# A change to a kernel

A Trainium2 kernel in raw Bass. Each change is traced through the code before it is run; then its result is given, and at the end why.

## The inputs

From the reference program:

~~~python
kernel_name = 'mk_decoder_postln_d1_seqx_r8_3b9038'
~~~

The reference program's inputs, by name, type and shape:

~~~text
x: float32 [4, 256, 256]
itok_BxS_13_99985: int32 [4, 256]
ctx_2048: float32 [4, 256, 256]
L0_attn_Wq: float32 [64, 256]
L0_attn_Wk: float32 [64, 256]
L0_attn_Wv: float32 [256, 256]
L0_attn_Wo: float32 [256, 256]
L0_ffn_Wr: float32 [256, 4]
L0_ffn_br: float32 [4]
L0_ffn_Wg: float32 [4, 256, 1024]
L0_ffn_Wu: float32 [4, 256, 1024]
L0_ffn_Wd: float32 [4, 1024, 256]
~~~

## The kernel

This version passes the check below. Parts that the changes do not touch are left out, as marked.

~~~python
from contextlib import ExitStack
import numpy as np
import concourse.bass as bass
from concourse import mybir
ALU = mybir.AluOpType
ACT = mybir.ActivationFunctionType
AX = mybir.AxisListType
F32 = mybir.dt.float32
F32R = mybir.dt.float32r
BF16 = mybir.dt.bfloat16
I32 = mybir.dt.int32
P = 128
D = 256
DK = D // P
BATCH, SEQ = 4, 256
TOKENS = BATCH * SEQ
CHUNKS = TOKENS // P
RANK = 64
E = 4
# ... lines 20 to 23 left out
FQ = F // NQ
T = (TOKENS + E * (P - 1)) // P
EPS = 1e-5
FAR = float(1 << 20)
LOG, TOK, ROW = D, D + E, 264
# ... lines 29 to 32 left out
PIECE = 512
GU = DK * 2 * FQ
CHUNK = GU + (FQ // P) * D
SLOTS = 3
CW = E + D + E
EARLY = 3
LATE = T - EARLY
SORTED = BATCH - 1
ROUTED = 7
WHOLE1 = -(-(TOKENS - E * (P - 1)) // P)
BLOCKS = E * CHUNKS
# ... lines 44 to 47 left out
def route_kernel(nc, aw, xT_in, x_in, ids_in, wr_in, br_in, ctx_in, ctxn_in, wffn_in, out):
    scr1 = nc.dram_tensor("x1_sorted", (T * P, ROW), F32).ap()
    scr2 = nc.dram_tensor("x2_sorted", (BLOCKS2 * P, ROW), F32).ap()
    with ExitStack() as ctx:
        def sb(name, shape, dt=F32):
            return ctx.enter_context(nc.sbuf_tensor(name, shape, dt))
        def sem(name):
            return ctx.enter_context(nc.semaphore(name))
        w_hi = sb("w_hi", [P, 2 * E * CHUNK], F32R)
        w_lo = sb("w_lo", [P, 2 * E * CHUNK], F32R)
        xr = sb("xr", [P, T * 2 * D], F32R)
        hT = sb("hT", [P, 2, 2, FQ], F32R)
        stage = sb("stage", [P, SLOTS, CHUNK])
        arena = sb("arena", [P, 7936])
        rows = sb("rows", [P, T, ROW])
        buf = sb("buf", [P, T, ROW])
        gate = sb("gate", [P, 2, FQ])
        hid = sb("hid", [P, 2, FQ])
        ones_f = sb("ones_f", [P, P])
# ... lines 67 to 78 left out
        ids = sb("ids", [P, CHUNKS], I32)
# ... lines 80 to 83 left out
        begins = sb("begins", [P, E, CHUNKS])
        ends = sb("ends", [P, E, CHUNKS])
        expert_of = sb("expert_of", [P, BLOCKS])
        expert_from = sb("expert_from", [P, E - 1])
        tile_no1 = sb("tile_no1", [P, T])
        ones32 = sb("ones32", [P, 3 * BLOCKS])
        prio = sb("prio", [P, E])
        mhalf = sb("mhalf", [P, T])
        idf = sb("idf", [P, CHUNKS])
        ge1 = sb("ge1", [P, E + 1, CHUNKS])
        m1 = sb("m1", [P, CHUNKS, E], BF16)
        m1cum = sb("m1cum", [P, CHUNKS + 1, E], BF16)
        pos1 = sb("pos1", [P, CHUNKS, E])
        key1 = sb("key1", [P, CHUNKS])
        moved = sb("moved", [P, CHUNKS])
        slot1 = sb("slot1", [P, CHUNKS], I32)
# ... lines 100 to 106 left out
        whole = sb("whole", [P, BLOCKS])
        nth = sb("nth", [P, BLOCKS])
        flags = sb("flags", [P, 3, BLOCKS])
        count3 = sb("count3", [P, 3, BLOCKS])
        slot_of = sb("slot_of", [P, BLOCKS])
        shift = sb("shift", [P, BLOCKS + 1])
        step_of = sb("step_of", [P, BLOCKS])
        block_no = sb("block_no", [P, T])
        past = sb("past", [P, T, E - 1])
        expert = sb("expert", [P, T])
        off1 = sb("off1", [P, T], I32)
# ... lines 118 to 124 left out
        mv = sb("mv", [P, 2, 2, 2])
        rstd = sb("rstd", [P, 2, 2])
# ... lines 127 to 130 left out
        lsum = sb("lsum", [P, T])
        topw = sb("topw", [P, T])
        reach = rows[:, T - 3, 0:CHUNKS * BLOCKS].rearrange("p (c j) -> p c j", c=CHUNKS)
        has_slot = rows[:, T - 2:T, :].rearrange("p t c -> p (t c)")[:, 0:T * BLOCKS].rearrange("p (t j) -> p t j", t=T)
# ... lines 135 to 150 left out
        is_slot = arena[:, T * D:T * D + T * BLOCKS].rearrange("p (t j) -> p t j", t=T)
        HALF = E * CHUNK
        CTXN, CTX = E * DK * D, E * DK * CW
        phase2 = w_hi[:, HALF + CTXN:HALF + CTXN + CTX + 4 * D].bitcast(F32)
# ... lines 155 to 158 left out
        ctxn = w_hi[:, HALF:HALF + CTXN].bitcast(F32).rearrange("p (e k f) -> p e k f", e=E, k=DK)
# ... lines 160 to 162 left out
        bank = [ctx.enter_context(nc.psum_tensor(f"bank{i}", [P, 512], F32)) for i in range(8)]
        pQK, pZ, pS, pT, pR1, pW = bank[0], bank[1], bank[2:4], bank[4], bank[6], bank[7]
        pO = [bank[5], bank[7]]
        pX, pG, pH, pY = [bank[0], bank[7]], [bank[1], bank[5]], bank[2], [bank[3], bank[4]]
        pR = bank[6][:, 0:(T + 2) * (E + 1)].rearrange("p (t e) -> p t e", e=E + 1)
        pWrSum, pBr, pM = bank[5][:, 0:E], bank[5][:, 8:8 + E], pR1[:, 160:160 + E * DK * E]
        pMT = [bank[0][0:E, :], bank[1][0:E, :]]
        fX = [bank[0], bank[7]]
        fA, fH, fY = [bank[1], bank[5]], [bank[2], bank[6]], [bank[3], bank[4]]
# ... lines 172 to 178 stand in the diff
        consts = sem("consts")
        pad_ready = sem("pad_ready")
        wvo_done, wvo_copied = sem("wvo_done"), sem("wvo_copied")
        m1_ready, r1_done, route1 = sem("m1_ready"), sem("r1_done"), sem("route1")
        qk_done, z_done, s_done, t_done, o_done = (sem(n) for n in ("qk_done", "z_done", "s_done", "t_done", "o_done"))
        qk_copied, z_copied, exp_done, aT_copied = (sem(n) for n in ("qk_copied", "z_copied", "exp_done", "aT_copied"))
        negmax_ready, o_read = sem("negmax_ready"), sem("o_read")
        var_ready, rstd_ready, row_ready = sem("var_ready"), sem("rstd_ready"), sem("row_ready")
        split_hi, split_lo, split_lo_dve = sem("split_hi"), sem("split_lo"), sem("split_lo_dve")
        dve_step = sem("dve_step")
        x_done, xhi_done, xlo_done, g_done = (sem(n) for n in ("x_done", "xhi_done", "xlo_done", "g_done"))
        silu_done, h_done, ht_done, hhi_done, hlo_done = (
            sem(n) for n in ("silu_done", "h_done", "ht_done", "hhi_done", "hlo_done"))
        y_done, y_read = sem("y_done"), sem("y_read")
        d_ctxn = sem("d_ctxn")
        br_done, wrc_ready, m_done, router = (
            sem(n) for n in ("br_done", "wrc_ready", "m_done", "router"))
        mT_done, mT_copied = sem("mT_done"), sem("mT_copied")
        aggr_ready, x1_copied, h1_copied = sem("aggr_ready"), sem("x1_copied"), sem("h1_copied")
        aggr2_ready, rstd2_ready = sem("aggr2_ready"), sem("rstd2_ready")
        pool_step, valid_step, valid_ready = sem("pool_step"), sem("valid_step"), sem("valid_ready")
        y_evicted = sem("y_evicted")
        nrs_ready, shift2_ready = sem("nrs_ready"), sem("shift2_ready")
        x2_ready, nmr_ready = sem("x2_ready"), sem("nmr_ready")
        mask_ready, r_done, slot_ready = (sem(n) for n in ("mask_ready", "r_done", "slot_ready"))
# ... lines 204 to 231 stand in the diff
            a = q * Q_PIECES + sum(share[:t])
            return range(a, a + share[t])
        CONSTS = 23
        items = [(q, t) for q in range(NQ) for t in range(T)]
        block = ctx.enter_context(nc.Block())
        @block.sync
# ... lines 238 to 246 stand in the diff
            sp.dma_start(xT[:, :, SEQ:], xT_rows[:, :, SEQ:]).then_inc(d_xT, 16)
            load_chunk(0)
            sp.dma_start(buf[:, 0:CHUNKS, 0:D], x_in.rearrange("p (c d) -> p c d", c=CHUNKS)).then_inc(d_x, 16)
            sp.wait_ge(pad_ready, 1)
            sp.dma_start(scr1[WHOLE1 * P:T * P, :].rearrange("(p r) c -> p r c", p=P),
                         padrow[:].unsqueeze(1).broadcast_to([P, T - WHOLE1, ROW])).then_inc(d_init1, 16)
            load_chunk(1)
# ... lines 254 to 260 stand in the diff
            def sorted_rows(t):
                sp.dma_start(rows[:, t, :], scr1[t * P:(t + 1) * P, :]).then_inc(d_rows[t], 16)
            sp.wait_ge(d_scat1[0], 16 * 2 * SORTED)
            for t in range(EARLY):
                sorted_rows(t)
            sp.wait_ge(d_scat1[1], 16 * (CHUNKS - 2 * SORTED))
            for t in range(EARLY, T):
                sorted_rows(t)
            sp.dma_start(pads2[:, HALF2:BLOCKS2, :],
                         padrow[:].unsqueeze(1).broadcast_to([P, BLOCKS2 - HALF2, ROW])).then_inc(d_init2, 16)
            for n in range(E, E + SLOTS):
                load_chunk(n)
            def first_row(t):
                return sp.value_load(row2[0:1, t:t + 1], min_val=0, max_val=(BLOCKS2 - 1) * P)
            def routed_row(t, r):
                sp.dma_start(rows[:, t, :], scr2[bass.ds(r, P), :]).then_inc(d_rows[t], 16)
            sp.wait_ge(row_table, 1)
            r = [first_row(t) for t in range(EARLY)]
            sp.wait_ge(d_scat2[0], 16 * ROUTED)
            for t in range(EARLY):
                routed_row(t, r[t])
            sp.wait_ge(row_table, 2)
            r = {t: first_row(t) for t in range(EARLY, EARLY + 2)}
            sp.wait_ge(d_scat2[1], 16 * (T - ROUTED))
# ... lines 285 to 288 left out
            for n in range(E + SLOTS, NQ * E):
                load_chunk(n)
            sp.wait_ge(d_out, 16 * T)
        @block.gpsimd
        def _(pool):
# ... lines 294 to 303 left out
            const(g.memset(ones_f[:], 1.0))
            const(g.memset(ones32[:], 1.0))
            const(g.memset(shift[:, 0:1], 0.0))
            const(g.memset(mhalf[:], -0.5))
            const(g.memset(lw[:], 0.5))
            const(g.memset(buf[:, :, LOG:ROW], 0.0))
            const(g.iota(tile_no[:], pattern=[[1, T]], base=0, channel_multiplier=0,
                         allow_small_or_imprecise_dtypes=True))
            const(g.iota(tile_no1[:], pattern=[[1, T]], base=1, channel_multiplier=0,
                         allow_small_or_imprecise_dtypes=True))
            const(g.iota(begins[:], pattern=[[REGION, E], [P, CHUNKS]], base=0, channel_multiplier=0,
                         allow_small_or_imprecise_dtypes=True))
            const(g.iota(ends[:], pattern=[[REGION, E], [P, CHUNKS]], base=P, channel_multiplier=0,
                         allow_small_or_imprecise_dtypes=True))
            const(g.iota(expert_of[:].rearrange("p (e c) -> p e c", e=E), pattern=[[1, E], [0, CHUNKS]], base=0,
                         channel_multiplier=0, allow_small_or_imprecise_dtypes=True))
            const(g.iota(expert_from[:], pattern=[[CHUNKS, E - 1]], base=CHUNKS, channel_multiplier=0,
# ... lines 321 to 327 left out
            g.memset(padrow[:, TOK:TOK + 1], FAR).then_inc(pad_ready, 1)
            const(g.affine_select(out=ident[:], in_=ident[:], compare_op=ALU.is_equal, fill=0.0, base=0,
                                  pattern=[[-1, P]], channel_multiplier=1))
            const(g.affine_select(out=below[:], in_=below[:], compare_op=ALU.is_gt, fill=0.0, base=0,
                                  pattern=[[1, P]], channel_multiplier=-1))
            const(g.iota(buf[:, 0:CHUNKS, TOK], pattern=[[P, CHUNKS]], base=0, channel_multiplier=1,
                         allow_small_or_imprecise_dtypes=True))
            assert const.n == CONSTS
            def split(k):
# ... lines 337 to 370 stand in the diff
                g.tensor_copy(buf[:, :, TOK], rows[:, :, TOK]).then_inc(valid_step, 1)
                g.tensor_scalar(out=valid[:], in0=rows[:, :, TOK], scalar1=float(TOKENS), scalar2=None,
                                op0=ALU.is_lt).then_inc(valid_step, 1)
                pool.wait_ge(valid_step, 2)
                g.tensor_tensor(out=prio2[:], in0=prio[:].unsqueeze(1).broadcast_to([P, T, E]),
                                in1=valid[:].unsqueeze(2).broadcast_to([P, T, E]), op=ALU.mult).then_inc(valid_ready, 1)
            def root2(n):
                a, b = GROUPS[n]
                pool.wait_ge(aggr2_ready, n + 1)
                g.tensor_scalar(out=ve2[:, a:b], in0=mv2[:, a:b, 1], scalar1=EPS, scalar2=None,
                                op0=ALU.add).then_inc(pool_step, 1)
                pool.wait_ge(pool_step, n + 1)
                g.tensor_tensor(out=rstd2[:, a:b], in0=ve2[:, a:b], in1=mhalf[:, a:b],
                                op=ALU.pow).then_inc(rstd2_ready, 1)
            def scatter2(t):
                pool.wait_ge(slot_ready, GROUP_OF[t] + 1)
                pool.wait_ge(x2_ready, t + 1)
                g.indirect_dma_start(out=scr2, out_offset=bass.IndirectOffsetOnAxis(ap=slot2[:, t:t + 1], axis=0),
                                     in_=buf[:, t, :], in_offset=None, bounds_check=E * REGION - 1,
# ... lines 390 to 396 left out
            root2(2)
            for t in range(3, ROUTED):
                scatter2(t)
            root2(3)
            root2(4)
            for t in range(ROUTED, T):
                scatter2(t)
            for q in range(NQ):
                for t in range(T):
# ... lines 406 to 415 stand in the diff
                                     oob_is_err=False).then_inc(d_out, 16)
        @block.tensor
        def _(pe):
            mm, tr = nc.tensor.matmul, nc.tensor.transpose
            def split_mm(dst, xhi, xlo, whi, wlo, start, stop):
                mm(dst, xhi, whi, start=start, stop=False)
                mm(dst, xhi, wlo, start=False, stop=False)
                return mm(dst, xlo, whi, start=False, stop=stop)
            idle_rhs = ones[:].unsqueeze(1).broadcast_to([P, 4, P])
            def idle_products(n):
                for _ in range(n):
                    mm(bank[2][:, :].rearrange("p (a b) -> p a b", a=4), ones[:], idle_rhs, start=True, stop=True)
            def qk_of(b):
                if b >= 1:
                    pe.wait_ge(qk_copied, 2 * b)
                for k in range(DK):
                    last = mm(pQK[:, 0:SEQ], wqk[:, k, :], xT[:, k, b * SEQ:(b + 1) * SEQ],
                              start=k == 0, stop=k == DK - 1)
                last.then_inc(qk_done, 1)
# ... lines 435 to 440 left out
            for d in range(DK):
                for k in range(DK):
                    last = mm(pW[:, d * D:(d + 1) * D], wv[:, k, d * P:(d + 1) * P], woT[:, k, :],
                              start=k == 0, stop=k == DK - 1)
            last.then_inc(wvo_done, 1)
            pe.wait_ge(consts, CONSTS)
            pe.wait_ge(m1_ready, CHUNKS)
            R1 = pR1[:, 0:CHUNKS * E]
            mm(R1, below[:], m1[:].rearrange("p c e -> p (c e)"), start=True, stop=False)
            mm(R1, ones[:], m1cum[:, 0:CHUNKS, :].rearrange("p c e -> p (c e)"), start=False, stop=True)
            mm(pR1[:, 64:64 + E], ones[:], m1cum[:, CHUNKS, :], start=True, stop=True)
            mm(pR1[:, 72:72 + E], ones[:], m1cum[:, 2 * SORTED, :], start=True, stop=True).then_inc(r1_done, 1)
            pe.wait_ge(d_wr, 32)
            for k in range(DK):
                mm(pWrSum, ones_f[:], wr[:, k, :], start=k == 0, stop=k == DK - 1)
            mm(pBr, one_row[:], br[:], start=True, stop=True).then_inc(br_done, 1)
            offs = {}
            def ctx_off(t):
                offs[t] = pe.value_load(off1[0:1, t:t + 1], min_val=0, max_val=(E - 1) * DK * CW)
                return offs[t]
            def router_product(h, k):
                if k == 0 and h == 0:
                    pe.wait_ge(d_ctxn, 16)
                    pe.wait_ge(wrc_ready, 1)
                    pe.wait_ge(qk_copied, 2 * BATCH)
                if k == 0 and h == 1:
                    pe.wait_ge(z_copied, BATCH)
                last = mm(pMT[h].rearrange("p (e f) -> p e f", e=2), wrc[:, k, :], ctxn[:, 2 * h:2 * h + 2, k, :],
                          start=k == 0, stop=k == DK - 1)
                if k == DK - 1:
                    last.then_inc(mT_done, 1)
            def ctx_router():
# ... lines 473 to 476 left out
                pe.wait_ge(tables, 1)
                ctx_off(0)
                for h in range(E // 2):
                    pe.wait_ge(mT_copied, h + 1)
                    for c in range(2 * DK):
                        o = (h * 2 * DK + c) * E
                        last = tr(pM[:, o:o + E], mT[:, h, c * P:(c + 1) * P], ident[0:E, 0:E])
                    if h == 0:
                        idle_products(3)
                last.then_inc(m_done, 1)
            def z_of(b):
# ... lines 488 to 490 left out
                for i in range(2):
                    for k in range(DK):
                        o = b * SEQ + i * P
                        last = mm(pZ[:, i * D:(i + 1) * D], xT[:, k, o:o + P], wvo[:, k, :],
                                  start=k == 0, stop=k == DK - 1)
                last.then_inc(z_done, 1)
            def scores(b):
# ... lines 498 to 500 left out
                for i in range(2):
                    last = mm(pS[b % 2][:, i * SEQ:(i + 1) * SEQ], qk[:, b % 2, 0, i * P:(i + 1) * P],
                              qk[:, b % 2, 1, :], start=True, stop=True)
                last.then_inc(s_done, 1)
            def turn(b):
# ... lines 506 to 508 left out
                for j in range(2):
                    for i in range(2):
                        last = tr(pT[:, j * SEQ + i * P:j * SEQ + (i + 1) * P],
                                  at[:, b % 2, i, j * P:(j + 1) * P], ident[:])
                last.then_inc(t_done, 1)
            def mix(b):
# ... lines 515 to 517 left out
                for i in range(2):
                    if b >= 1:
                        pe.wait_ge(o_read, 2 * (b - 1) + i + 1)
                    for j in range(2):
                        last = mm(pO[i][:, 0:D], aT[:, b % 2, j, i * P:(i + 1) * P],
                                  zt[:, b % 2, j, :], start=j == 0, stop=j == 1)
                    last.then_inc(o_done, 1)
# ... lines 525 to 546 left out
            def tx(t):
# ... lines 548 to 550 left out
                for k in range(DK):
                    last = tr(pX[t % 2][:, k * P:(k + 1) * P], rows[:, t, k * P:(k + 1) * P], ident[:])
                last.then_inc(x_done, 1)
            def up(t):
# ... lines 555 to 558 left out
                for k in range(DK):
                    last = mm(pG[t % 2][:, 0:E + D], x1T[t % 2][:, k * P:(k + 1) * P], ctx_f[:, bass.ds(off + k * CW, E + D)],
                              start=k == 0, stop=k == DK - 1)
                last.then_inc(g_done, 1)
                if t + 1 < T:
                    ctx_off(t + 1)
            def th(t):
# ... lines 566 to 568 left out
                for k in range(DK):
                    last = tr(pH[:, k * P:(k + 1) * P], hid[:, t % 2, k * P:(k + 1) * P], ident[:])
                last.then_inc(ht_done, 1)
            def down(t):
# ... lines 573 to 579 left out
                for k in range(DK):
                    last = mm(pY[t % 2][:, 0:D + E], h1T[t % 2][:, k * P:(k + 1) * P],
                              ctx_f[:, bass.ds(off + (k * CW + E), D + E)],
                              start=k == 0 and t not in ADDED_BY_PE, stop=k == DK - 1)
                last.then_inc(y_done, 1)
            def rank(n):
# ... lines 586 to 588 left out
                for s in range(a, b):
                    end = T + 2 if s < ROUTED else T + 1
                    last = mm(pR[:, s + 1:end, :], ones[:], m2[:, s:s + 1, :].broadcast_to([P, end - s - 1, E + 1]),
                              start=False, stop=s == T - 1, skip_group_check=True)
                last.then_inc(r_done, 1)
# ... lines 594 to 598 left out
            pe.wait_ge(o_read, CHUNKS)
# ... lines 600 to 620 left out
            def ftx(t):
                pe.wait_ge(d_rows[t], 32)
                if t >= 2:
                    pe.wait_ge(xlo_done, t - 1)
                for k in range(DK):
                    last = tr(fX[t % 2][:, k * P:(k + 1) * P], rows[:, t, k * P:(k + 1) * P], ident[:])
                last.then_inc(x_done, 1)
            def w_off(j):
                t = items[j][1]
                offs[j] = pe.value_load(off2[0:1, t:t + 1], min_val=0, max_val=(E - 1) * CHUNK)
                return offs[j]
            def fup(j):
# ... lines 633 to 639 stand in the diff
                    pe.wait_ge(h_done, T + j - 1)
                for k in range(DK):
                    w = bass.ds(off + ((q % 2) * E * CHUNK + k * 2 * FQ), 2 * FQ)
                    last = split_mm(fA[j % 2][:, :], x2s(t, 0)[:, k * P:(k + 1) * P], x2s(t, 1)[:, k * P:(k + 1) * P],
                                    w_hi[:, w], w_lo[:, w], k == 0, k == DK - 1)
                last.then_inc(g_done, 1)
            def fth(j):
                pe.wait_ge(h_done, T + j + 1)
                if j >= 2:
                    pe.wait_ge(hlo_done, j - 1)
                for k in range(FQ // P):
                    last = tr(fH[j % 2][:, k * P:(k + 1) * P], hid[:, (T + j) % 2, k * P:(k + 1) * P], ident[:])
                last.then_inc(ht_done, 1)
            def fdown(j):
# ... lines 654 to 659 left out
                for k in range(FQ // P):
                    w = bass.ds(off + ((q % 2) * E * CHUNK + GU + k * D), D)
                    last = split_mm(fY[j % 2][:, 0:D], hT[:, b, 0, k * P:(k + 1) * P], hT[:, b, 1, k * P:(k + 1) * P],
                                    w_hi[:, w], w_lo[:, w], k == 0, k == FQ // P - 1)
                last.then_inc(y_done, 1)
            pe.wait_ge(tables, 2)
            ftx(0)
            rank(4)
            for i in range(len(items) + 2):
                if i == EARLY:
                    fth(i - 1)
                    fdown(i - 2)
                    pe.wait_ge(tables, 3)
# ... lines 673 to 687 left out
        def _(act):
# ... lines 689 to 700 left out
                if b >= 2:
                    act.wait_ge(o_done, 2 * (b - 1))
                a(zt[:, b % 2, :, :].rearrange("p c d -> p (c d)"), pZ[:, :], ACT.Copy).then_inc(z_copied, 1)
            def exps(b):
                act.wait_ge(negmax_ready, b + 1)
                if b >= 2:
                    act.wait_ge(t_done, b - 1)
                for i in range(2):
                    a(at[:, b % 2, i, :], pS[b % 2][:, i * SEQ:(i + 1) * SEQ], ACT.Exp, bias=negmax[:, b % 2, i:i + 1],
# ... lines 710 to 721 stand in the diff
                    split(done[0])
                    done[0] += 1
            copy_qk(0)
            copy_z(0)
            splits(ACT_SPLITS[0])
            copy_qk(1)
            exps(0)
            copy_z(1)
            splits(ACT_SPLITS[1])
# ... lines 731 to 738 left out
            splits(ACT_SPLITS[2])
            copy_z(2)
            copy_aT(1)
            copy_qk(3)
            exps(2)
            splits(ACT_SPLITS[3])
            copy_aT(2)
            splits(ACT_SPLITS[4])
            exps(3)
            splits(ACT_SPLITS[5])
            copy_z(3)
# ... lines 750 to 756 stand in the diff
                act.wait_ge(mT_done, h + 1)
                a(mT[:, h, :], pMT[h], ACT.Copy).then_inc(mT_copied, 1)
            act.wait_ge(m_done, 1)
            a(ctx4[:, :, :, E + D:CW], pM.rearrange("p (e k n) -> p e k n", e=E, k=DK), ACT.Copy).then_inc(router, 1)
            def x1copy(t):
                act.wait_ge(x_done, t + 1)
                if t >= 2:
                    act.wait_ge(g_done, t - 1)
                a(x1T[t % 2], pX[t % 2][:, 0:D], ACT.Copy).then_inc(x1_copied, 1)
            def silu(t):
                act.wait_ge(g_done, t + 1)
                if t >= 2:
                    act.wait_ge(h_done, t - 1)
                a(rows[:, t, LOG:LOG + E], pG[t % 2][:, 0:E], ACT.Copy)
                a(gate[:, t % 2, :], pG[t % 2][:, E:E + D], ACT.Silu).then_inc(silu_done, 1)
            def h1copy(t):
                act.wait_ge(ht_done, t + 1)
                if t >= 2:
                    act.wait_ge(y_done, t - 1)
                a(h1T[t % 2], pH[:, 0:D], ACT.Copy).then_inc(h1_copied, 1)
            def norm2(t):
                act.wait_ge(shift2_ready, t + 1)
                a(buf[:, t, 0:D], buf[:, t, 0:D], ACT.Identity, bias=nmr2[:, t:t + 1],
# ... lines 780 to 787 left out
            def evict(t):
                act.wait_ge(y_done, t + 1)
                a(buf[:, t, 0:XL], pY[t % 2][:, 0:XL], ACT.Copy).then_inc(y_evicted, 1)
# ... lines 791 to 815 left out
            def fsilu(j):
                act.wait_ge(g_done, T + j + 1)
                act.wait_ge(h_done, T + j - 1)
                a(gate[:, (T + j) % 2, :], fA[j % 2][:, 0:FQ], ACT.Silu).then_inc(silu_done, 1)
# ... lines 820 to 823 left out
            def norm_row(t):
                act.wait_ge(nmr_ready, t + 1)
                a(buf[:, t, 0:D], buf[:, t, 0:D], ACT.Identity, bias=nmr[:, t % 2:t % 2 + 1],
                  scale=rstd[:, t % 2, 0:1]).then_inc(out_ready, 1)
            fxhi(0)
            for i in range(len(items) + 4):
# ... lines 830 to 844 left out
                if i < len(items):
                    q, t = items[i]
                    if q + 1 < NQ:
                        for k in quarter_pieces(q + 1, t):
                            split(k)
                if i == T:
                    a(lexp[:], rows[:, :, LOG:LOG + E], ACT.Exp).then_inc(lexp_done, 1)
        @block.vector
        def _(dve):
            v = nc.vector
            steps = [0]
            def step(ins):
                steps[0] += 1
                ins.then_inc(dve_step, 1)
                dve.wait_ge(dve_step, steps[0])
            def per_block(counts):
                return counts.unsqueeze(2).broadcast_to([P, E, CHUNKS])
            def by_expert(row):
                return row.rearrange("p (e c) -> p e c", e=E)
            def running(out, flags):
                step(v.tensor_tensor_scan(out=out, data0=ones32[:, 0:flags.shape[1]], data1=flags, initial=0.0,
                                          op0=ALU.mult, op1=ALU.add))
# ... lines 867 to 869 left out
            def early_chosen():
                step(v.scalar_tensor_tensor(out=flags[:, 0, :], in0=nth[:], scalar=float(EARLY), in1=whole[:],
                                            op0=ALU.is_le, op1=ALU.mult))
            step(v.memset(m1cum[:], 0.0))
            for e in range(1, E):
                step(v.memset(m1cum[:, 0, e:e + 1], float(e * (REGION // P))))
# ... lines 876 to 879 left out
            for e in range(1, E):
                step(v.tensor_scalar(out=ge1[:, e, :], in0=idf[:], scalar1=float(e * PER_EXPERT), scalar2=None,
# ... lines 882 to 884 left out
            for c in range(CHUNKS):
                v.tensor_tensor(out=m1cum[:, c + 1, :], in0=m1cum[:, c, :], in1=m1[:, c, :],
                                op=ALU.add).then_inc(m1_ready, 1)
# ... lines 888 to 892 left out
            v.scalar_tensor_tensor(out=wrc[:], in0=pWrSum.unsqueeze(1).broadcast_to([P, DK, E]), scalar=-1.0 / D,
                                   in1=wr[:], op0=ALU.mult, op1=ALU.add).then_inc(wrc_ready, 1)
            def maxes(b):
                dve.wait_ge(s_done, b + 1)
                v.tensor_reduce(out=negmax[:, b % 2, :], in_=pS[b % 2][:, :].rearrange("p (i j) -> p i j", i=2),
                                axis=AX.X, op=ALU.max, negate=True).then_inc(negmax_ready, 1)
            dve.wait_ge(consts, CONSTS)
            dve.wait_ge(r1_done, 1)
            early_flags(pR1[:, 72:72 + E])
            early_chosen()
            step(v.tensor_tensor(out=by_expert(whole[:]), in0=per_block(pR1[:, 64:64 + E]), in1=ends[:], op=ALU.is_ge))
            step(v.tensor_tensor(out=by_expert(flags[:, 2, :]), in0=per_block(pR1[:, 64:64 + E]), in1=begins[:],
                                 op=ALU.is_gt))
            step(v.tensor_tensor(out=flags[:, 1, :], in0=whole[:], in1=flags[:, 0, :], op=ALU.subtract))
            step(v.tensor_tensor(out=flags[:, 2, :], in0=flags[:, 2, :], in1=whole[:], op=ALU.subtract))
            running(count3[:].rearrange("p s j -> p (s j)"), flags[:].rearrange("p s j -> p (s j)"))
# ... lines 909 to 914 stand in the diff
            step(v.tensor_tensor(out=step_of[:], in0=shift[:, 1:BLOCKS + 1], in1=shift[:, 0:BLOCKS], op=ALU.subtract))
            step(v.tensor_tensor(out=pos1[:], in0=pR1[:, 0:CHUNKS * E].rearrange("p (c e) -> p c e", e=E), in1=m1[:],
                                 op=ALU.mult))
            step(v.tensor_reduce(out=key1[:], in_=pos1[:], axis=AX.X, op=ALU.add))
            step(v.tensor_tensor(out=reach, in0=key1[:].unsqueeze(2).broadcast_to([P, CHUNKS, BLOCKS]),
                                 in1=begins[:].rearrange("p e c -> p (e c)").unsqueeze(1).broadcast_to([P, CHUNKS, BLOCKS]),
                                 op=ALU.is_ge))
            step(v.tensor_tensor(out=reach, in0=reach,
                                 in1=step_of[:].unsqueeze(1).broadcast_to([P, CHUNKS, BLOCKS]), op=ALU.mult))
            step(v.tensor_reduce(out=moved[:], in_=reach, axis=AX.X, op=ALU.add))
            v.tensor_tensor(out=slot1[:], in0=key1[:], in1=moved[:], op=ALU.add).then_inc(route1, 1)
# ... lines 926 to 928 left out
            def variance_eps(buf, i):
                return v.scalar_tensor_tensor(out=mv[:, buf, i, 1:2], in0=mv[:, buf, i, 1:2], scalar=EPS,
                                              in1=ones_f[:, 0:1], op0=ALU.add, op1=ALU.mult)
            def row_moments(b, i):
                c = 2 * b + i
                row = buf[:, c, 0:D]
                dve.wait_ge(o_done, c + 1)
                v.scalar_tensor_tensor(out=row, in0=pO[i][:, 0:D], scalar=rinv[:, b % 2, i:i + 1],
                                       in1=row, op0=ALU.mult, op1=ALU.add).then_inc(o_read, 1)
                dve.wait_ge(o_read, c + 1)
                step(v.bn_stats(stats[:, i, :], row))
# ... lines 940 to 969 stand in the diff
                    dve.wait_ge(ht_done, t - 1)
                v.tensor_tensor(out=hid[:, t % 2, :], in0=pG[t % 2][:, E:E + D], in1=gate[:, t % 2, :],
                                op=ALU.mult).then_inc(h_done, 1)
            def residual(t):
                if t in ADDED_BY_PE:
                    dve.wait_ge(y_evicted, t - ADDED_BY_PE[0] + 1)
                    v.bn_stats(stats[:, t % 2, :], buf[:, t, 0:D]).then_inc(y_read, 1)
                    dve.wait_ge(y_read, t + 1)
                else:
                    dve.wait_ge(y_done, t + 1)
                    v.tensor_tensor(out=buf[:, t, 0:XL], in0=pY[t % 2][:, 0:XL], in1=rows[:, t, 0:XL],
                                    op=ALU.add).then_inc(y_read, 1)
                    dve.wait_ge(y_read, t + 1)
                    step(v.bn_stats(stats[:, t % 2, :], buf[:, t, 0:D]))
                last = v.bn_aggr(mv2[:, t, :], stats[:, t % 2, :])
                if t in GROUP_ENDING:
                    last.then_inc(aggr2_ready, 1)
            def choose(n):
                a, b = GROUPS[n]
                w = b - a
                lm = buf[:, a:b, LOG:LOG + E]
# ... lines 991 to 993 left out
                step(v.tensor_tensor(out=logit[:, a:b, :], in0=lm,
                                     in1=rstd2[:, a:b].unsqueeze(2).broadcast_to([P, w, E]), op=ALU.mult))
                step(v.tensor_tensor(out=logit[:, a:b, :], in0=logit[:, a:b, :],
                                     in1=br_all[:].unsqueeze(1).broadcast_to([P, w, E]), op=ALU.add))
                step(v.tensor_reduce(out=lmax[:, a:b], in_=logit[:, a:b, :], axis=AX.X, op=ALU.max))
                step(v.tensor_tensor(out=lm, in0=logit[:, a:b, :],
                                     in1=lmax[:, a:b].unsqueeze(2).broadcast_to([P, w, E]), op=ALU.subtract))
                step(v.scalar_tensor_tensor(out=lw[:, a:b, 0:E], in0=lm, scalar=0.0, in1=prio2[:, a:b, :],
                                            op0=ALU.is_ge, op1=ALU.mult))
                step(v.tensor_reduce(out=lwmax[:, a:b], in_=lw[:, a:b, :], axis=AX.X, op=ALU.max))
                v.tensor_tensor(out=m2[:, a:b, :], in0=lw[:, a:b, :],
                                in1=lwmax[:, a:b].unsqueeze(2).broadcast_to([P, w, E + 1]),
                                op=ALU.is_equal).then_inc(mask_ready, 1)
            def place(n):
# ... lines 1008 to 1010 left out
                step(v.tensor_tensor(out=pos2[:, a:b, :], in0=pR[:, a:b, :], in1=m2[:, a:b, :], op=ALU.mult))
                with nc.allow_low_precision(reason="row numbers below 2^21, exact in the sum's fp32"):
                    v.tensor_reduce(out=slot2[:, a:b], in_=pos2[:, a:b, :], axis=AX.X, op=ALU.add).then_inc(slot_ready, 1)
            def row_tables(a, b):
                w = b - a
                step(v.tensor_tensor(out=is_slot[:, a:b, :], in0=nth[:].unsqueeze(1).broadcast_to([P, w, BLOCKS]),
                                     in1=tile_no[:, 0:w].unsqueeze(2).broadcast_to([P, w, BLOCKS]), op=ALU.is_le))
                step(v.tensor_reduce(out=block_no[:, a:b], in_=is_slot[:, a:b, :], axis=AX.X, op=ALU.add))
                v.scalar_tensor_tensor(out=row2[:, a:b], in0=block_no[:, a:b], scalar=float(P), in1=ones_f[:, 0:w],
                                       op0=ALU.mult, op1=ALU.mult).then_inc(row_table, 1)
                step(v.tensor_tensor(out=past[:, a:b, :], in0=block_no[:, a:b].unsqueeze(2).broadcast_to([P, w, E - 1]),
                                     in1=expert_from[:].unsqueeze(1).broadcast_to([P, w, E - 1]), op=ALU.is_ge))
                step(v.tensor_reduce(out=expert[:, a:b], in_=past[:, a:b, :], axis=AX.X, op=ALU.add))
                v.scalar_tensor_tensor(out=off2[:, a:b], in0=expert[:, a:b], scalar=float(CHUNK), in1=ones_f[:, 0:w],
                                       op0=ALU.mult, op1=ALU.mult).then_inc(tables, 1)
# ... lines 1026 to 1039 left out
            def low_part(k):
                _, _, src, hi, lo = all_pieces[k]
                dve.wait_ge(split_hi, k + 1)
                v.tensor_tensor(out=lo, in0=src, in1=hi.bitcast(F32), op=ALU.subtract).then_inc(split_lo_dve, 1)
            los = iter(LO_BY_DVE)
            for _ in range(LOS_BEFORE):
                low_part(next(los))
            for i in range(T):
                hidden(i)
                for _ in range(LOS_BEHIND[i] if i < len(LOS_BEHIND) else 0):
# ... lines 1050 to 1077 left out
            def fhidden(j):
                dve.wait_ge(silu_done, T + j + 1)
                dve.wait_ge(ht_done, T + j - 1)
                v.tensor_tensor(out=hid[:, (T + j) % 2, :], in0=fA[j % 2][:, FQ:2 * FQ], in1=gate[:, (T + j) % 2, :],
                                op=ALU.mult).then_inc(h_done, 1)
# ... lines 1083 to 1086 left out
            def fsum(j):
# ... lines 1088 to 1091 left out
                elif q < NQ - 1:
                    v.tensor_tensor(out=acc[:, t, :], in0=fY[j % 2][:, 0:D], in1=acc[:, t, :],
                                    op=ALU.add).then_inc(y_read, 1)
                if q == NQ - 2:
                    dve.wait_ge(y_read, T + j + 1)
                    step(v.scalar_tensor_tensor(out=acc[:, t, :], in0=acc[:, t, :], scalar=topw[:, t:t + 1],
                                                in1=rows[:, t, 0:D], op0=ALU.mult, op1=ALU.add))
            def gates():
                dve.wait_ge(lexp_done, 1)
                step(v.reduce_sum(lsum[:], lexp[:], AX.X))
                step(v.reciprocal(topw[:], lsum[:]))
                step(v.tensor_copy(outidx[:], rows[:, :, TOK]))
            def finish(t):
                dve.wait_ge(y_done, T + len(items) - T + t + 1)
                r = buf[:, t, 0:D]
                v.scalar_tensor_tensor(out=r, in0=fY[(len(items) - T + t) % 2][:, 0:D], scalar=topw[:, t:t + 1],
                                       in1=acc[:, t, :], op0=ALU.mult, op1=ALU.add).then_inc(y_read, 1)
                dve.wait_ge(y_read, len(items) + t + 1)
                step(v.bn_stats(stats[:, t % 2, :], r))
# ... lines 1111 to 1117 stand in the diff
                                       in1=rstd[:, t % 2, 0:1], op0=ALU.mult, op1=ALU.mult).then_inc(nmr_ready, 1)
            for i in range(len(items) + 3):
                if i == EARLY:
                    fhlo(i - 1)
                    fxlo(i)
                    fxlo(i + 1)
                    fhidden(i)
                else:
                    if 1 <= i and i + 1 < T and i + 1 != EARLY:
                        fxlo(i + 1)
# ... lines 1128 to 1139 left out
def kernel(**inputs):
# ... lines 1141 to 1153 left out
    for q in range(NQ):
        f = slice(q * FQ, (q + 1) * FQ)
        for e in range(E):
            gu = rows_first(np.concatenate([wg[e][:, f], wu[e][:, f]], 1), DK)
            chunks.append(np.concatenate([gu, rows_first(wd[e][f, :], FQ // P)], 1))
    arrays = {
        "in_attn_w": np.ascontiguousarray(aw),
        "in_xT": rows_first(x.T, DK),
        "in_x_tok": rows_first(x, CHUNKS),
        "in_ids": np.ascontiguousarray(np.asarray(inputs["itok_BxS_13_99985"]).reshape(CHUNKS, P).T),
# ... lines 1164 to 1173 left out
    got = run_bass_kernel_spmd(nc, [arrays], core_ids=[0]).results[0]["out_tokens"]
    return got.reshape(BATCH, SEQ, D)
~~~

## The check

Each version is built for the chip and then run in the instruction-level simulator with its race detector on. The run must end, and the outputs must be finite and agree with the reference within bounds. A version can fail by a data race, a semaphore race, a deadlock, NaN or inf, wrong values, a read of memory that it has not written, or a refusal by the build. The simulator fills memory that was never written with NaN and refuses most reads of bytes that still belong to an earlier tile.

## Change 1, to the kernel above

~~~diff
--- before.py
+++ after.py
@@ -172,7 +172,7 @@
         d_aqk, d_avo, d_xT0, d_xT, d_x, d_ids, d_wr = (
             sem(n) for n in ("d_aqk", "d_avo", "d_xT0", "d_xT", "d_x", "d_ids", "d_wr"))
         d_init1, d_init2 = sem("d_init1"), sem("d_init2")
-        d_chunk = [sem(f"d_chunk{i}") for i in range(SLOTS)]
+        d_chunk, d_beside = [sem(f"d_chunk{i}") for i in range(SLOTS)], sem("d_beside")
         d_rows = [sem(f"d_rows{t}") for t in range(T)]
         d_scat1, d_scat2, d_out = [sem(f"d_scat1_{i}") for i in range(2)], [sem(f"d_scat2_{i}") for i in range(2)], sem("d_out")
         d_ctx = sem("d_ctx")
@@ -204,28 +204,42 @@
         tables, row_table = sem("tables"), sem("row_table")
         lexp_done, topw_ready = sem("lexp_done"), sem("topw_ready")
         out_ready = sem("out_ready")
-        LN3 = CHUNKS
+        LN1, LN3 = 0, CHUNKS
         PIECES = CHUNK // PIECE
-        LO_BY_DVE = range(4, 12)
+        LO_BY_DVE = [9, 10, 11, 4, 5, 6, 7, 8]
+        LO_BY_POOL = [k for k in range(E * PIECES) if k not in LO_BY_DVE]
         LOS_BEFORE, LOS_BEHIND = 4, [2, 2]
-        def wait_los(eng, end):
-            by_dve = sum(k < end for k in LO_BY_DVE)
-            if by_dve:
-                eng.wait_ge(split_lo_dve, by_dve)
-            if end > by_dve:
-                eng.wait_ge(split_lo, end - by_dve)
+        def wait_los_of(eng, n):
+            k = (n + 1) * PIECES
+            if n < E:
+                last = max([LO_BY_DVE.index(j) for j in LO_BY_DVE if j // PIECES == n], default=-1)
+                if last >= 0:
+                    eng.wait_ge(split_lo_dve, last + 1)
+                last = max([LO_BY_POOL.index(j) for j in LO_BY_POOL if j // PIECES == n], default=-1)
+                if last >= 0:
+                    eng.wait_ge(split_lo, last + 1)
+            else:
+                eng.wait_ge(split_lo, k - len(LO_BY_DVE))
+        BESIDE = SLOTS
+        beside = [gate[:].rearrange("p b f -> p (b f)"), hid[:].rearrange("p b f -> p (b f)"),
+                  buf[:, CHUNKS:CHUNKS + 2, :].rearrange("p t c -> p (t c)")[:, 0:PIECE]]
+        def slot(n):
+            return n if n < SLOTS else (n - BESIDE - 1) % SLOTS
+        def filling(n):
+            return 1 if n < SLOTS else (n - BESIDE - 1) // SLOTS + 2
+        def staged(n, i):
+            return beside[i] if n == BESIDE else stage[:, slot(n), i * PIECE:(i + 1) * PIECE]
         def piece_list(n):
             got = []
             for i in range(PIECES):
                 q, e = divmod(n, E)
                 o = ((q % 2) * E + e) * CHUNK + i * PIECE
-                got.append((stage[:, n % SLOTS, i * PIECE:(i + 1) * PIECE], w_hi[:, o:o + PIECE], w_lo[:, o:o + PIECE]))
+                got.append((staged(n, i), w_hi[:, o:o + PIECE], w_lo[:, o:o + PIECE]))
             return got
         all_pieces = [(n, i) + p for n in range(NQ * E) for i, p in enumerate(piece_list(n))]
         Q_PIECES = E * PIECES
         ACT_SPLITS = [2, 1, 3, 1, 2, 2, 1]
-        POOL_SPLITS = [4, 0, 0, 0, 0]
-        assert sum(ACT_SPLITS) == sum(POOL_SPLITS) + len(LO_BY_DVE) == Q_PIECES
+        assert sum(ACT_SPLITS) == Q_PIECES
         share = [0, 1, 1, 2, 1, 2, 1, 2, 1, 1, 0]
         assert sum(share) == Q_PIECES and len(share) == T
         def quarter_pieces(q, t):
@@ -238,9 +252,12 @@
         def _(sp):
             xT_rows = xT_in.rearrange("p (k n) -> p k n", k=DK)
             def load_chunk(n):
-                if n >= SLOTS:
-                    wait_los(sp, (n - SLOTS + 1) * PIECES)
-                sp.dma_start(stage[:, n % SLOTS, :], wffn_in[n]).then_inc(d_chunk[n % SLOTS], 16)
+                if n > BESIDE:
+                    wait_los_of(sp, n - SLOTS if n > BESIDE + SLOTS else n - SLOTS - 1)
+                sp.dma_start(stage[:, slot(n), :], wffn_in[n]).then_inc(d_chunk[slot(n)], 16)
+            def load_beside():
+                for i in range(PIECES):
+                    sp.dma_start(beside[i], wffn_in[BESIDE][:, i * PIECE:(i + 1) * PIECE]).then_inc(d_beside, 16)
             sp.dma_start(awt[:, 0:QKW], aw[:, 0:QKW]).then_inc(d_aqk, 16)
             sp.dma_start(xT[:, :, 0:SEQ], xT_rows[:, :, 0:SEQ]).then_inc(d_xT0, 16)
             sp.dma_start(awt[:, QKW:], aw[:, QKW:]).then_inc(d_avo, 16)
@@ -254,7 +271,7 @@
             sp.dma_start(ctxn, ctxn_in.rearrange("p (e k f) -> p e k f", e=E, k=DK)).then_inc(d_ctxn, 16)
             load_chunk(2)
             sp.dma_start(ctx4[:, :, :, E:E + D], ctx_in.rearrange("p (e k d) -> p e k d", e=E, k=DK)).then_inc(d_ctx, 16)
-            load_chunk(3)
+            load_beside()
             pads2 = scr2.rearrange("(p r) c -> p r c", p=P)
             HALF2 = BLOCKS2 // 2
             sp.dma_start(pads2[:, 0:HALF2, :], padrow[:].unsqueeze(1).broadcast_to([P, HALF2, ROW])).then_inc(d_init2, 16)
@@ -337,34 +354,26 @@
                 _, _, src, hi, lo = all_pieces[k]
                 pool.wait_ge(split_hi, k + 1)
                 g.tensor_tensor(out=lo, in0=src, in1=hi.bitcast(F32), op=ALU.subtract).then_inc(split_lo, 1)
-            def roots1(b):
-                pool.wait_ge(var_ready, 2 * b + 2)
-                g.tensor_tensor(out=rstd[:, b % 2, :], in0=mv[:, b % 2, :, 1], in1=mhalf[:, 0:2],
-                                op=ALU.pow).then_inc(rstd_ready, 1)
-            def root3(t):
-                pool.wait_ge(var_ready, LN3 + t + 1)
-                g.tensor_tensor(out=rstd[:, t % 2, 0:1], in0=mv[:, t % 2, 0, 1:2], in1=mhalf[:, 0:1],
+            def root(n, buf, i):
+                pool.wait_ge(var_ready, n + 1)
+                g.tensor_tensor(out=rstd[:, buf, i:i + 1], in0=mv[:, buf, i, 1:2], in1=mhalf[:, 0:1],
                                 op=ALU.pow).then_inc(rstd_ready, 1)
             def scatter1(c):
                 pool.wait_ge(row_ready, c + 1)
                 g.indirect_dma_start(out=scr1, out_offset=bass.IndirectOffsetOnAxis(ap=slot1[:, c:c + 1], axis=0),
                                      in_=buf[:, c, :], in_offset=None, bounds_check=T * P - 1,
                                      oob_is_err=False).then_inc(d_scat1[c // (2 * SORTED)], 16)
-            done = 0
-            for _ in range(POOL_SPLITS[0]):
-                split(done)
-                done += 1
             pool.wait_ge(route1, 1)
             pool.wait_ge(d_init1, 16)
             for b in range(BATCH):
-                roots1(b)
+                for i in range(2):
+                    root(LN1 + 2 * b + i, b % 2, i)
                 for i in range(2):
                     scatter1(2 * b + i)
-                for _ in range(POOL_SPLITS[b + 1]):
-                    split(done)
-                    done += 1
-            done += len(LO_BY_DVE)
-            assert done == Q_PIECES
+            pool.wait_ge(split_lo_dve, len(LO_BY_DVE))
+            for k in range(Q_PIECES):
+                if k not in LO_BY_DVE:
+                    split(k)
             def validity():
                 for t in range(T):
                     pool.wait_ge(d_rows[t], 16)
@@ -406,10 +415,10 @@
                     if q < NQ - 1:
                         for k in quarter_pieces(q + 1, t):
                             split(k)
-            root3(0)
+            root(LN3, 0, 0)
             for t in range(T):
                 if t + 1 < T:
-                    root3(t + 1)
+                    root(LN3 + t + 1, (t + 1) % 2, 0)
                 pool.wait_ge(out_ready, t + 1)
                 g.indirect_dma_start(out=out, out_offset=bass.IndirectOffsetOnAxis(ap=outidx[:, t:t + 1], axis=0),
                                      in_=buf[:, t, 0:D], in_offset=None, bounds_check=TOKENS - 1,
@@ -633,7 +642,9 @@
                 q, t = items[j]
                 off = w_off(j)
                 if t == 0:
-                    wait_los(pe, (q + 1) * Q_PIECES)
+                    if q == 0:
+                        pe.wait_ge(split_lo_dve, len(LO_BY_DVE))
+                    pe.wait_ge(split_lo, (q + 1) * Q_PIECES - len(LO_BY_DVE))
                 if q == 0:
                     pe.wait_ge(xlo_done, t + 1)
                 if j >= 2:
@@ -710,12 +721,15 @@
                       accum_out=esum[:, b % 2, i:i + 1]).then_inc(exp_done, 1)
             def split(k):
                 n, _, src, hi, _ = all_pieces[k]
-                act.wait_ge(d_chunk[n % SLOTS], 16 * (n // SLOTS + 1))
+                if n == BESIDE:
+                    act.wait_ge(d_beside, 16 * PIECES)
+                else:
+                    act.wait_ge(d_chunk[slot(n)], 16 * filling(n))
                 if n >= E:
                     act.wait_ge(y_done, T + (n // E - 1) * T)
                 a(hi, src, ACT.Copy).then_inc(split_hi, 1)
             act.wait_ge(consts, CONSTS)
-            a(gate[:, 0, 0:1], ones_f[:, 0:1], ACT.Exp)
+            a(lsum[:, 0:1], ones_f[:, 0:1], ACT.Exp)
             done = [0]
             def splits(n):
                 for _ in range(n):
@@ -750,7 +764,7 @@
             copy_aT(3)
             splits(ACT_SPLITS[6])
             assert done[0] == Q_PIECES
-            a(gate[:, 0, 0:1], ones_f[:, 0:1], ACT.Silu)
+            a(lsum[:, 0:1], ones_f[:, 0:1], ACT.Silu)
             act.wait_ge(wrc_ready, 1)
             a(ctx4[:, :, :, 0:E], wrc[:].unsqueeze(1).broadcast_to([P, E, DK, E]), ACT.Copy).then_inc(router, 1)
             for h in range(E // 2):
@@ -909,6 +923,13 @@
             maxes(0)
             step(v.tensor_tensor(out=count3[:], in0=count3[:], in1=flags[:], op=ALU.mult))
             step(v.tensor_reduce(out=slot_of[:], in_=count3[:].rearrange("p s j -> p j s"), axis=AX.X, op=ALU.add))
+            step(v.tensor_tensor(out=has_slot, in0=slot_of[:].unsqueeze(1).broadcast_to([P, T, BLOCKS]),
+                                 in1=tile_no1[:].unsqueeze(2).broadcast_to([P, T, BLOCKS]), op=ALU.is_equal))
+            step(v.tensor_tensor(out=has_slot, in0=has_slot,
+                                 in1=expert_of[:].unsqueeze(1).broadcast_to([P, T, BLOCKS]), op=ALU.mult))
+            step(v.tensor_reduce(out=expert[:], in_=has_slot, axis=AX.X, op=ALU.add))
+            v.scalar_tensor_tensor(out=off1[:], in0=expert[:], scalar=float(DK * CW), in1=ones_f[:, 0:T],
+                                   op0=ALU.mult, op1=ALU.mult).then_inc(tables, 1)
             maxes(1)
             step(v.scalar_tensor_tensor(out=shift[:, 1:BLOCKS + 1], in0=slot_of[:], scalar=float(P),
                                         in1=ends[:].rearrange("p e c -> p (e c)"), op0=ALU.mult, op1=ALU.subtract))
@@ -940,30 +961,23 @@
                 step(v.bn_aggr(mv[:, b % 2, i, :], stats[:, i, :]))
                 variance_eps(b % 2, i).then_inc(var_ready, 1)
             def row_norm(b, i):
-                dve.wait_ge(rstd_ready, b + 1)
+                dve.wait_ge(rstd_ready, LN1 + 2 * b + i + 1)
                 row = buf[:, 2 * b + i, 0:D]
                 v.scalar_tensor_tensor(out=row, in0=row, scalar=mv[:, b % 2, i, 0:1],
                                        in1=rstd[:, b % 2, i:i + 1].broadcast_to([P, D]),
                                        op0=ALU.subtract, op1=ALU.mult).then_inc(row_ready, 1)
-            def middle_offsets():
-                step(v.tensor_tensor(out=has_slot, in0=slot_of[:].unsqueeze(1).broadcast_to([P, T, BLOCKS]),
-                                     in1=tile_no1[:].unsqueeze(2).broadcast_to([P, T, BLOCKS]), op=ALU.is_equal))
-                step(v.tensor_tensor(out=has_slot, in0=has_slot,
-                                     in1=expert_of[:].unsqueeze(1).broadcast_to([P, T, BLOCKS]), op=ALU.mult))
-                step(v.tensor_reduce(out=expert[:], in_=has_slot, axis=AX.X, op=ALU.add))
-                v.scalar_tensor_tensor(out=off1[:], in0=expert[:], scalar=float(DK * CW), in1=ones_f[:, 0:T],
-                                       op0=ALU.mult, op1=ALU.mult).then_inc(tables, 1)
             dve.wait_ge(d_x, 16)
             for b in range(BATCH):
-                if b == BATCH - 1:
-                    middle_offsets()
                 inverse_sums(b)
                 row_moments(b, 0)
                 row_moments(b, 1)
+                row_norm(b, 0)
+                if b == 0:
+                    row_norm(b, 1)
                 if b + 2 < BATCH:
                     maxes(b + 2)
-                row_norm(b, 0)
-                row_norm(b, 1)
+                if b >= 1:
+                    row_norm(b, 1)
             def hidden(t):
                 dve.wait_ge(silu_done, t + 1)
                 if t >= 2:
@@ -1111,7 +1125,7 @@
                 step(v.bn_aggr(mv[:, t % 2, 0, :], stats[:, t % 2, :]))
                 variance_eps(t % 2, 0).then_inc(var_ready, 1)
             def finish_norm(t):
-                dve.wait_ge(rstd_ready, BATCH + t + 1)
+                dve.wait_ge(rstd_ready, LN3 + t + 1)
                 if t >= 2:
                     dve.wait_ge(out_ready, t - 1)
                 v.scalar_tensor_tensor(out=nmr[:, t % 2:t % 2 + 1], in0=mv[:, t % 2, 0, 0:1], scalar=-1.0,
~~~

### Trace

1. The hunks, in order.
- Semaphores: `d_beside` is added.
- Helpers: `LN1`, reordered `LO_BY_DVE`, `LO_BY_POOL`, `wait_los_of`, `slot`, `filling`, `staged`. `beside` aliases `gate`, `hid` and `buf[:, 8:10]`. `POOL_SPLITS` and `wait_los` go.
- SP: `load_chunk` has new waits and slots. Chunk 3 goes through `load_beside`.
- Pool: one root per row. The early splits go, and pieces 0 to 3 follow a wait on `split_lo_dve`.
- Pool end: `root3` becomes `root`.
- PE `fup`: the waits on `split_lo_dve` and `split_lo` are written out.
- ACT `split`: `d_beside`, `slot`, `filling`. The two table warm-up writes move from `gate` to `lsum`.
- DVE: the middle-offset block moves up (`has_slot`, `expert`, `off1`, `tables`). The row norms are reordered and their waits renumbered. `finish_norm` waits with `LN3`.

2. Shapes. `hid[:, t % 2, :]` takes `pG[..., E:E + D]`, so FQ = 256. CHUNK = 1024 + 512 = 1536, PIECES = 3, Q_PIECES = 12, T = 11. `gate` and `hid` flatten to 512 fp32 each, one piece. Two rows of `buf` give 528, cut to 512. All three destinations fit, and wffn slices of 512 columns match.

3. Slots. Chunks 0, 1, 2 use slots 0, 1, 2, filling 1. Chunk 4 gives slot 0, filling 2; chunk 6 slot 2, filling 2; chunk 7 slot 0, filling 3; chunk 15 slot 2, filling 5. One DMA per filling adds 16, so `16 * filling(n)` is exact. `d_beside` gets three DMAs and its only wait is for 48, the full sum, so the Trainium skill's warning about partial counts on a shared DMA semaphore does not bite.

4. Slot reuse. `load_chunk(4)` waits for chunk 0: pieces 0 to 2 lie at `LO_BY_POOL` indices 0 to 2, so `split_lo >= 3`. `load_chunk(5)`: piece 5 is index 4 of `[9, 10, 11, 4, 5, 6, 7, 8]`, so `split_lo_dve >= 5`, and piece 3 gives `split_lo >= 4`. `load_chunk(6)`: `split_lo_dve >= 8`. `load_chunk(7)` waits for chunk 4: 15 - 8 = 7, which is 4 Pool pieces plus 12, 13, 14. `load_chunk(15)` waits for chunk 12: 39 - 8 = 31, right. A DVE or Pool low part follows `split_hi`, so the ACT read is covered too.

5. PE. At q = 0, `split_lo_dve >= 8` and `split_lo >= 4`, all 12 pieces. At q = 1, 24 - 8 = 16. These match.

6. Does Pool's wait for 8 low parts deadlock? DVE does four before `hidden(0)`, two after it and two after `hidden(1)`. Those need silu 0 and 1, hence rows 0 and 1, whose scatters Pool has already issued. SP posts all sorted rows before it blocks in `load_chunk(4)`. On the printed lines the cycle does not close.

7. Roots. Pool waits `var_ready >= n + 1` for n = 2b + i and increments once. DVE waits `2b + i + 1`: 1, 2 for b = 0 and 7, 8 for b = 3. LN3 = 8 follows with `LN3 + t + 1`. DVE rewrites `mv[:, b % 2]` at b + 2 only after `row_norm(b, ...)` saw both roots. For b = 0 `maxes(2)` comes after both norms. Besides `var_ready`, and `row_ready` for the scatters, Pool needs only `route1` and `d_init1` here, both produced earlier. No loop.

8. Moved offsets. `has_slot` needs 352 of the 528 columns of `rows[:, 9:11]`; `reach` is in row 8. `slot_of` was produced by the preceding step, and `consts` was waited on. Sorted rows 9 and 10 arrive only after every scatter. `tables` reaches 1 earlier and the later increments 2 and 3 keep their order. This closes.

9. `beside[2]` covers all of `buf[:, 8, 0:264]`, including columns that `g.memset(buf[:, :, LOG:ROW], 0.0)` writes. SP's `wait_ge(pad_ready, 1)` precedes `load_beside`, and that increment is on a later Pool instruction. Each core takes its shares in order and completion joins all eight, so the memset is finished. Pool's later write is `buf[:, :, TOK]` in `validity`, behind `pool.wait_ge(split_lo_dve, 8)`, so after low part 11. `residual(8)` is on DVE after its own low parts, and any `evict(8)` follows `y_done`, which descends from `h_done` of tile 8. The leftover weights in columns 261 to 263 are finite, and no printed computation uses them.

10. `beside[1]` is `hid`. Low part 10 reads it on DVE before `hidden(0)` writes `hid[:, 0, :]` on DVE, in the same strict FIFO. `hidden(0)` also waits for silu, which is after ACT's split 10 in the ACT stream. Closed.

11. `beside[0]` is `gate`. Readers: ACT `split(9)` and DVE `low_part(9)`, whose line is `v.tensor_tensor(out=lo, in0=src, in1=hi.bitcast(F32), ...)`. The next writer is ACT, `a(gate[:, t % 2, :], pG[t % 2][:, E:E + D], ACT.Silu)` at t = 0 and 1. Split 9 is on the same queue. What orders low part 9 before silu 0?

12. silu 0 waits `g_done >= 1` and, at t < 2, nothing on DVE. `g_done` comes from `up(0)`, which needs `x1T`, the router columns and row 0. Row 0 needs `d_scat1[0] >= 96`, the six scatters up to `row_norm(2, 1)`. PE's `pe.wait_ge(o_read, CHUNKS)` descends from `row_moments(3, 1)`. Both DVE points come before `row_norm(3, ...)`, and low part 9 is issued after those. The order is therefore the wrong way round: ancestors of silu 0 on DVE all precede the low part.

13. Which later signal could carry it? Low parts increment only `split_lo_dve`. Its printed waiters are SP at `load_chunk(5)`, after all sorted rows are posted; Pool before pieces 0 to 3; and PE in `fup`. None lies ahead of silu 0. After the first four low parts, DVE's next instruction is `hidden(0)`, which itself waits for `silu_done`, so no later DVE increment can help. Reordering 9 to the front makes the read early in time but adds no edge.

14. Lines 555 to 558, 600 to 620 and 791 to 815 are left out; they are unchanged, and the kernel before had no use for such a wait, since `gate` was not a source then. The verdict rests on the printed waits. The same gap holds for silu 1 against columns 256 to 511 of the piece.

15. `lsum` warm-ups: ACT writes column 0, and DVE's `reduce_sum` comes after `lexp_done` from ACT. Closed.

16. Weighing. The counts, slots and deadlock checks close. The open item is the cross-engine write after read on `gate`: DVE low part 9 against ACT silu 0, with no semaphore path. In time the read would usually win, so values may be right, but the race detector should report two unordered accesses. The forecast is a data race on `gate`; the remaining doubt is a wait in an omitted line.

Verdict before the run: it fails with a data race (chance of passing: 24 in 100).

### Result

The version failed with a data race.

~~~text
RaceCondition: Single-core race (core 0)
WRITE(gate) without proper synchronization with prior op READ(gate) which is DVE instruction #93, but this WRITE is only synchronized with DVE instructions through #87.
Prior Instruction I-4821 : DVE TensorTensor wait:S[split_hi]>=10 out=[dt.float32r@w_lo_set+4608:[[12288, 128], [1, 512]]] in=[dt.float32@gate_set:[[512, 128], [1, 512]], dt.float32@w_hi_set+4608:[[12288, 128], [1, 512]]] op=AluOpType.subtract  update:S[split_lo_dve]++1
Current Instruction I-4062 : ACT Activation out=[dt.float32@gate_set:[[512, 128], [1, 256]]] in=[dt.float32@bank1_set+4:[[512, 128], [1, 256]], 0, 1, 0] func=ActivationFunctionType.Silu  update:S[silu_done]++1
~~~

## Trying a fix

Steps 11 to 13 found it: DVE #93 (I-4821, `split_hi` >= 10, so low part 9) reads `gate`; ACT I-4062 is `silu(0)`, synchronized only through DVE #87. ACT must wait for `split_lo_dve` >= 1, since piece 9 leads `LO_BY_DVE`. `hid` and `buf` stay ordered.

~~~diff
--- before.py
+++ after.py
@@ -783,4 +783,6 @@
                     act.wait_ge(h_done, t - 1)
                 a(rows[:, t, LOG:LOG + E], pG[t % 2][:, 0:E], ACT.Copy)
+                if t == 0:
+                    act.wait_ge(split_lo_dve, LO_BY_DVE.index(BESIDE * PIECES) + 1)
                 a(gate[:, t % 2, :], pG[t % 2][:, E:E + D], ACT.Silu).then_inc(silu_done, 1)
             def h1copy(t):
~~~

The wait asks for count 1, which low part 9 alone supplies, and `silu(1)` follows it on ACT. No cycle appears on the printed lines: low part 9 needs only `split_hi` >= 10, ACT issues all twelve splits before `silu(0)`, and DVE issues low part 9 before `hidden(0)`. What remains is a left-out DVE line before the low parts, or a second race or stall from the later Pool splits that this fault hid. Chance of passing: 87 in 100.

The patched version failed with a data race.

~~~text
RaceCondition: Single-core race (core 0)
WRITE(hid) without proper synchronization with prior op READ(hid) which is DVE instruction #94, but this WRITE is only synchronized with DVE instructions through #93.
Prior Instruction I-4824 : DVE TensorTensor wait:S[split_hi]>=11 out=[dt.float32r@w_lo_set+5120:[[12288, 128], [1, 512]]] in=[dt.float32@hid_set:[[512, 128], [1, 512]], dt.float32@w_hi_set+5120:[[12288, 128], [1, 512]]] op=AluOpType.subtract  update:S[split_lo_dve]++1
Current Instruction I-4830 : DVE TensorTensor wait:S[silu_done]>=1 out=[dt.float32@hid_set:[[512, 128], [1, 256]]] in=[dt.float32@bank1_set+4:[[512, 128], [1, 256]], dt.float32@gate_set:[[512, 128], [1, 256]]] op=AluOpType.mult  update:S[h_done]++1
~~~

### A second try, on top of the first

The first race is gone and one it hid now shows: that patch fell short. Both accesses are DVE. I-4824, DVE #94, is low part 10 (`split_hi` >= 11), which reads all 512 columns of `hid`. I-4830 is `hidden(0)`, which writes columns 0 to 255 and waits for `silu_done` >= 1. `silu(0)` now waits for `split_lo_dve` >= 1, which reaches only #93, low part 9. Step 10, and the first cause after it, took DVE issue order as enough. The line at fault is `beside`, which lends `hid` as a source, with no completion wait before its next writer. The wait has to count low part 10, second in `LO_BY_DVE`, so 2; `silu_done` then carries both. Low part 11's read of `buf[:, 8:10]` stays covered by 8 on Pool, and for `residual(8)` by the `h_done` chain to `y_done`.

~~~diff
--- before.py
+++ after.py
@@ -784,5 +784,5 @@
                 a(rows[:, t, LOG:LOG + E], pG[t % 2][:, 0:E], ACT.Copy)
                 if t == 0:
-                    act.wait_ge(split_lo_dve, LO_BY_DVE.index(BESIDE * PIECES) + 1)
+                    act.wait_ge(split_lo_dve, LO_BY_DVE.index(BESIDE * PIECES + 1) + 1)
                 a(gate[:, t % 2, :], pG[t % 2][:, E:E + D], ACT.Silu).then_inc(silu_done, 1)
             def h1copy(t):
~~~

The count becomes 2, reached when low parts 9 and 10 have both completed. `silu(0)` then follows both, and `hidden(0)` and `hidden(1)` follow it through `silu_done`. No cycle arises: DVE issues four low parts before `hidden(0)`, and these need only splits that ACT has already issued. The remaining risk is a race on `buf[:, 8:10]`, where the order rests partly on left-out lines of the `y_done` chain, or a stall from the later Pool splits. Chance of passing: 87 in 100.

The patched version passed the check.

The run confirms count 2 in the simulator; no chip ran it. It cures both races, and it also orders `silu(0)` behind low part 10, which `gate` alone does not need. A DVE wait for 2 in `hidden(0)`, with 1 kept in `silu(0)`, should avoid that extra order; it was not run. The first cause's "`hid` and `buf` stay ordered" was false for `hid`; the second's chain from `h_done` to `y_done` is a guess at left-out waits. The whole passed; no hunk is proven alone.

## Why change 1 failed

A write needs a semaphore path from every earlier read of the same bytes on another engine. The first message shows that rule. The Trainium skill's architecture overview calls unsynchronised access by independent engines a real hazard. A chip could therefore corrupt low parts of piece 9 if DVE lagged; not run.

The second message gives the rule for one engine: the check wants the completion of the earlier read to reach the write, and place in DVE's queue does not supply it. It can arrive through another engine, as it does here through `silu_done`. That message shows what the check demands; it is no evidence that a chip would overwrite `hid` too early.

Before the change no weights lay in `gate` or `hid`. Every low part read its source from `stage`, and `load_chunk` refilled a slot only behind `wait_los`, so no activation write could meet a low part's read.

The trace in hindsight. The forecast was right about `gate`, and steps 11 to 13 decided it. It missed the fault on `hid`: step 10's "in the same strict FIFO" ended in "Closed", and the second run refuted that. Step 9 leans on the same kind of order for `residual(8)`; there the wait for `y_done` likely carries the completion, and the patched version drew no message.

Step 13 is incomplete: "Its printed waiters are SP at `load_chunk(5)`" omits `load_chunk(6)`, which waits for `split_lo_dve >= 8`, as step 4 has it. It also follows the sorted rows, so the conclusion stands.

Step 14 guesses that the omitted PE and ACT lines hold no such wait; the first message settles this for `silu(0)`. For `silu(1)` the missing path was an inference, and no message shows it. Step 3's chunk 15 rests on an unprinted NQ.

The closed doubts on `buf`, counts and deadlock fit the patched version, as far as the simulator shows.

To carry over. When staging data is moved into an idle buffer that is written again later, list every reader of the staged bytes and find, for each, a semaphore path to every later writer of those bytes or, for a writer on the reader's own engine, a wait or an explicit drain. Putting the read first in its own queue gives the other engine no order, and the race detector does not take it as order between two DVE compute instructions either.
